# A change to a kernel

A Trainium2 kernel in raw Bass. Each change is traced through the code before it is run; then its result is given, and at the end why.

## The inputs

From the reference program:

~~~python
kernel_name = 'mk_prb_d2_jaxref_r8_cd4c79'
~~~

The reference program's inputs, by name, type and shape:

~~~text
L0_attn_x: float32 [4, 512, 128]
L0_attn_Wq: float32 [512, 128]
L0_attn_Wk: float32 [512, 128]
L0_attn_Wv: float32 [1024, 128]
L0_ffn_gate_w: float32 [128, 8]
L0_ffn_gate_b: float32 [8]
L0_ffn_w1: float32 [8, 128, 512]
L0_ffn_b1: float32 [8, 512]
L0_ffn_w2: float32 [8, 512, 128]
L0_ffn_b2: float32 [8, 128]
L1_attn_Wq: float32 [64, 128]
L1_attn_Wk: float32 [64, 128]
L1_attn_Wphi: float32 [64]
L1_attn_Wy_w: float32 [128, 128]
L1_attn_Wy_b: float32 [128]
L1_attn_We_w: float32 [128, 64]
L1_attn_We_b: float32 [128]
L1_ffn_gate_w: float32 [128, 8]
L1_ffn_gate_b: float32 [8]
L1_ffn_w1: float32 [8, 128, 256]
L1_ffn_b1: float32 [8, 256]
L1_ffn_w2: float32 [8, 128, 256]
L1_ffn_b2: float32 [8, 256]
L1_ffn_wg: float32 [8, 256, 256]
L1_ffn_bg: float32 [8, 256]
L1_ffn_w3: float32 [8, 256, 128]
L1_ffn_b3: float32 [8, 128]
~~~

## The kernel

This version passes the check below. Parts that the changes do not touch are left out, as marked.

~~~python
from contextlib import ExitStack
import math
import concourse.bass as bass
from concourse import mybir
F32 = mybir.dt.float32
BF16 = mybir.dt.bfloat16
F16 = mybir.dt.float16
U32 = mybir.dt.uint32
ALU = mybir.AluOpType
ACT = mybir.ActivationFunctionType
AX = mybir.AxisListType
P = 128
B, N, D = 4, 512, 128
TOK = B * N
NT = TOK // P
TB = N // P
H, R = 8, 64
E = 8
CAP = 80
SLOTS = E * CAP
ST = SLOTS // P
F0 = 512
FT = F0 // P
DFF = 256
GT = DFF // P
A = 64
BLK = 64
PAIRS = BLK // 2
QUADS = 4
GROUPS = PAIRS // QUADS
# ... lines 31 to 37 left out
class Chain:
    def __init__(self, eng, sem, base=0):
        self.eng, self.sem, self.base, self.n = eng, sem, base, 0
    def step(self, ins):
        self.n += 1
        ins.then_inc(self.sem, 1)
# ... lines 44 to 52 left out
    chain.link(dve.reduce_max(top, values, axis=AX.X))
    chain.link(dve.tensor_tensor(tie, values, per_tile(top, E), ALU.is_equal))
    chain.link(dve.tensor_tensor(tie, tie, desc, ALU.mult))
    chain.link(dve.reduce_max(rank, tie, axis=AX.X))
    chain.link(dve.tensor_tensor(mask, desc, per_tile(rank, E), ALU.is_equal))
def norm_scale(dve, chain, x, stats, mv, std, rstd, var_ready, std_ready):
    for t in range(NT):
        chain.step(dve.bn_stats(stats[:, t, :], x[:, t, :]))
    chain.done()
    for t in range(NT):
        chain.step(dve.bn_aggr(mv[:, t, :], stats[:, t, :]))
    chain.done()
    dve.tensor_scalar(std, mv[:, :, 1], LN_EPS, None, ALU.add).then_inc(var_ready, 1)
    dve.wait_ge(std_ready, 1)
    chain.link(dve.reciprocal(rstd, std))
def layers_kernel(nc, x, wqk, wv, gate0_w, gate0_b, w1, b1, w2, b2,
                  a_wq, a_wk, a_phi, a_wy, a_wyb, a_we, a_web,
                  gate1_w, gate1_b, e_w1, e_b1, e_w2, e_b2, e_wg, e_bg, e_w3, e_b3, out):
    g = Memory()
    g.gate0_w, g.gate0_b, g.gate1_w, g.gate1_b = gate0_w, gate0_b, gate1_w, gate1_b
    g.wqk, g.wv, g.w1, g.b1, g.w2, g.b2 = wqk, wv, w1, b1, w2, b2
    g.a_wq, g.a_wk, g.a_phi, g.a_wy, g.a_wyb, g.a_we, g.a_web = a_wq, a_wk, a_phi, a_wy, a_wyb, a_we, a_web
    g.e_w1, g.e_b1, g.e_w2, g.e_b2, g.e_wg, g.e_bg, g.e_w3, g.e_b3 = e_w1, e_b1, e_w2, e_b2, e_wg, e_bg, e_w3, e_b3
    with ExitStack() as ctx:
        def sb(name, shape, dt=F32):
            return ctx.enter_context(nc.sbuf_tensor(name, shape, dt))
# ... lines 79 to 98 stand in the diff
        def take(*shape, dt=F32):
            n = math.prod(shape) * (4 if dt in (F32, U32) else 2) // 4
            v = g.arena[:, g.taken:g.taken + n]
            g.taken += n
            assert g.taken <= 2 * PAIRS * N
            if dt != F32:
                v = v.bitcast(dt)
            if len(shape) == 2:
                v = v.rearrange("p (a b) -> p a b", a=shape[0])
            elif len(shape) == 3:
                v = v.rearrange("p (a b c) -> p a b c", a=shape[0], b=shape[1])
            return v
        g.disp = nc.dram_tensor("disp", (SLOTS, D), F32, kind="Internal").ap()
        g.eout = nc.dram_tensor("eout", (SLOTS, D), F32, kind="Internal").ap()
        g.x_tiles = x.rearrange("b (t p) d -> p (b t) d", p=P)
        g.out_tiles = out.rearrange("b (t p) d -> p (b t) d", p=P)
        g.xn = take(NT, D)
        g.wqk_sb = take(H, P)
        g.wv_sb = take(H * D)
        g.w1_sb = take(E, F0)
        g.w2_sb = take(E, FT, D)
# ... lines 120 to 129 stand in the diff
        def sb(name, shape, dt=F32):
            return ctx.enter_context(nc.sbuf_tensor(name, shape, dt))
        def sem(name):
            return ctx.enter_context(nc.semaphore(name))
        tri = sb("tri", [P, P], BF16)
        ones = sb("ones", [P, P], BF16)
        place0 = sb("place0", [P, NT, E])
        past = sb("past", [P, NT])
        maskb = sb("maskb", [P, NT, E], BF16)
        ex = sb("ex", [P, NT, E])
# ... lines 140 to 145 left out
        scatter_at = sb("scatter_at", [P, NT], U32)
        zeros = sb("zeros", [P, ST * D])
        gw = sb("gw", [P, E])
        psX = ctx.enter_context(nc.psum_tensor("psX", [P, 4, 512], F32))
        psL = ctx.enter_context(nc.psum_tensor("psL", [P, NT, E], F32))
# ... lines 151 to 160 left out
        def _(sp):
            sp.dma_start(g.x1[:], g.x_tiles).then_inc(x_in, 16)
            sp.dma_start(gw[:], g.gate0_w).then_inc(gate_in, 16)
            sp.dma_start(g.gateb[:], g.gate0_b.partition_broadcast(P)).then_inc(gate_in, 16)
# ... lines 165 to 169 left out
            sp.dma_start(g.w1_sb, g.w1.rearrange("e d f -> d e f")).then_inc(w_in, 16)
            sp.dma_start(g.w2_sb.rearrange("p e t d -> p (e t) d"),
                         g.w2.rearrange("e (t p) d -> p (e t) d", p=P)).then_inc(w_in, 16)
            sp.dma_start(g.b1_sb, g.b1).then_inc(w_in, 16)
            sp.dma_start(g.b2_sb[0:1, :, :], g.b2.rearrange("(o e) d -> o e d", o=1)).then_inc(w_in, 16)
# ... lines 175 to 201 left out
        def _(act):
            act.wait_ge(var_ready, 1)
            act.activation(g.std[:], g.std[:], ACT.Sqrt).then_inc(std_ready, 1)
            for c in range(4):
                act.wait_ge(xT_done, c + 1)
                act.activation(g.xnT[:, c * 512:(c + 1) * 512], psX[:, c, :], ACT.Copy).then_inc(xT_kept, 1)
            act.wait_ge(shifted, 1)
            act.activation(ex[:], ex[:], ACT.Exp).then_inc(exp_done, 1)
        @block.vector
        def _(dve):
# ... lines 212 to 222 left out
            dve.tensor_copy(maskb[:], g.mask1[:]).then_inc(mask_ready, 1)
            dve.tensor_tensor(ex[:], g.lg[:], per_tile(g.top[:], E), ALU.subtract).then_inc(shifted, 1)
# ... lines 225 to 240 left out
            dve.tensor_copy(g.gather_at[:], own[:]).then_inc(places, 1)
# ... lines 242 to 250 left out
        def _(pe):
            pe.wait_ge(consts, 6)
            for t in range(NT):
                pe.wait_ge(xn_ready, t + 1)
                ins = pe.transpose(psX[:, t // TB, (t % TB) * P:(t % TB + 1) * P], g.xn[:, t, :], g.ident[:])
                if t % TB == TB - 1:
                    ins.then_inc(xT_done, 1)
            pe.wait_ge(gate_in, 32)
            for t in range(NT):
                if t % TB == 0:
                    pe.wait_ge(xT_kept, t // TB + 1)
                ins = pe.matmul(psL[:, t, :], g.xnT[:, t * P:(t + 1) * P], gw[:], start=True, stop=True)
            ins.then_inc(logits_done, 1)
# ... lines 264 to 268 left out
def first_layer(nc, g, take):
    STEPS = H * TB
    with ExitStack() as ctx:
        def sem(name):
            return ctx.enter_context(nc.semaphore(name))
        xTb = take(N)
        V = take(TB, H * D)
        qT = take(2, N)
        kT = take(2, N)
        ex = take(3, N)
        pT = take(2, TB, N)
        rows = take(ST, D)
# ... lines 281 to 285 left out
        nmax = take(4)
        den = take(4)
        rden = take(4)
        ps = ctx.enter_context(nc.psum_tensor("ps0", [P, 8, 512], F32))
        SB, TBK, PJ, AV = (0, 1, 2), (3, 4), 5, 6
# ... lines 291 to 302 left out
        def _(sp):
            sp.dma_start(rows, g.disp.rearrange("(t p) d -> p t d", p=P)).then_inc(rows_in, 16)
# ... lines 305 to 308 left out
        def _(pool):
            pool.memset(one_row[0:1, :], 1.0).then_inc(prep, 1)
            pool.memset(qT[R:P, :, :], 0.0).then_inc(zeroed, 1)
            pool.memset(kT[R:P, :, :], 0.0).then_inc(zeroed, 1)
            pool.wait_ge(eo_out, 16)
            for t in range(NT):
                pool.indirect_dma_start(
                    g.gathered[:, t, :], None, g.eout,
                    bass.IndirectOffsetOnAxis(ap=g.gather_at[:, t:t + 1], axis=0)).then_inc(gathered_in, 16)
            pool.wait_ge(gathered_in, 16 * NT)
        @block.scalar
        def _(act):
            act.wait_ge(rowsT_done, 1)
            act.activation(rowsT[:, 0:512], ps[:, 0, :], ACT.Copy).then_inc(rowsT_kept, 1)
            act.activation(rowsT[:, 512:SLOTS], ps[:, 1, 0:SLOTS - 512], ACT.Copy).then_inc(rowsT_kept, 1)
            for e in range(E):
# ... lines 325 to 327 left out
                for f in range(FT):
                    act.activation(hT[:, e % 2, f, :], ps[:, 2 + e % 2, f * CAP:(f + 1) * CAP],
                                   ACT.Gelu_apprx_tanh, bias=g.b1_sb[:, e, f:f + 1]).then_inc(h_kept, 1)
            with act.Fori(0, B) as b:
                for j in range(2 * TB):
                    act.wait_ge(v_done, b * 2 * TB + j + 1)
                    if j % 2 == 0:
                        act.activation(V[:, j // 2, 0:512], ps[:, TBK[0], :], ACT.Copy).then_inc(v_kept, 1)
# ... lines 336 to 358 left out
        def _(dve):
# ... lines 360 to 363 left out
            with dve.Fori(0, B) as b:
# ... lines 365 to 372 left out
                def max_step(s):
# ... lines 374 to 376 left out
                    dve.reduce_max(nmax[:, s % 4:s % 4 + 1], ps[:, SB[s % 3], :], axis=AX.X,
                                   negate=True).then_inc(nmax_ready, 1)
# ... lines 379 to 399 left out
        def _(pe):
            pe.wait_ge(rows_in, 16)
            for t in range(ST):
                ins = pe.transpose(ps[:, t // 4, (t % 4) * P:(t % 4 + 1) * P], rows[:, t, :], g.ident[:])
            ins.then_inc(rowsT_done, 1)
            pe.wait_ge(rowsT_kept, 2)
            pe.wait_ge(prep, 1)
            def up(e):
                if e >= 2:
                    pe.wait_ge(h_kept, FT * (e - 1))
                for f in range(FT):
                    ins = pe.matmul(ps[:, 2 + e % 2, f * CAP:(f + 1) * CAP], g.w1_sb[:, e, f * P:(f + 1) * P],
                                    rowsT[:, e * CAP:(e + 1) * CAP], start=True, stop=True)
                ins.then_inc(h_done, 1)
            def down(e):
                pe.wait_ge(h_kept, FT * (e + 1))
                if e >= 2:
                    pe.wait_ge(eo_kept, e - 1)
                pe.matmul(ps[0:CAP, 4 + e % 2, 0:D], one_row[0:1, 0:CAP], g.b2_sb[0:1, e, :], start=True, stop=False)
                for f in range(FT):
                    ins = pe.matmul(ps[0:CAP, 4 + e % 2, 0:D], hT[:, e % 2, f, :], g.w2_sb[:, e, f, :],
                                    start=False, stop=(f == FT - 1))
                ins.then_inc(eo_done, 1)
# ... lines 423 to 429 left out
            pe.sem_inc(o_done, 1)
            with pe.Fori(0, B) as b:
# ... lines 432 to 438 left out
                def project(h):
                    if h >= 1:
                        pe.wait_ge(qk_kept, b * 2 * H + 2 * h)
                    pe.matmul(ps[:, PJ, :], g.wqk_sb[:, h, :], xTb, start=True, stop=True).then_inc(qk_done, 1)
                def scores(s):
                    h, t = s // TB, s % TB
                    if t == 0:
                        pe.wait_ge(qk_kept, b * 2 * H + 2 * (h + 1))
                    if s >= 3:
                        pe.wait_ge(exp_ready, b * STEPS + s - 2)
                    pe.matmul(ps[:, SB[s % 3], :], qT[:, h % 2, t * P:(t + 1) * P], kT[:, h % 2, :],
                              start=True, stop=True).then_inc(s_done, 1)
                def transpose_p(s):
# ... lines 452 to 454 left out
                    for m in range(TB):
                        ins = pe.transpose(ps[:, TBK[s % 2], m * P:(m + 1) * P], ex[:, s % 3, m * P:(m + 1) * P],
                                           g.ident[:])
                    ins.then_inc(pT_done, 1)
                def weigh(h):
                    pe.wait_ge(pT_kept, b * STEPS + (h + 1) * TB)
                    for m in range(TB):
                        ins = pe.matmul(ps[:, AV, :], V[:, m, h * D:(h + 1) * D], pT[:, h % 2, m, :],
                                        start=(h == 0 and m == 0), stop=(h == H - 1 and m == TB - 1))
                    ins.then_inc(av_done, 1)
# ... lines 465 to 478 left out
                for t in range(TB):
                    ins = pe.transpose(ps[:, TBK[0], t * P:(t + 1) * P], oT[:, t * P:(t + 1) * P], g.ident[:])
                ins.then_inc(o_done, 1)
def second_route(nc, g, take):
    with ExitStack() as ctx:
        def sb(name, shape, dt=F32):
            return ctx.enter_context(nc.sbuf_tensor(name, shape, dt))
        def sem(name):
            return ctx.enter_context(nc.semaphore(name))
# ... lines 488 to 495 left out
        psX = ctx.enter_context(nc.psum_tensor("psX1", [P, 4, 512], F32))
        psL = ctx.enter_context(nc.psum_tensor("psL1", [P, NT, E], F32))
# ... lines 498 to 505 left out
        def _(sp):
            sp.dma_start(gw, g.gate1_w).then_inc(gate_in, 16)
            sp.dma_start(g.gateb[:], g.gate1_b.partition_broadcast(P)).then_inc(gate_in, 16)
            sp.dma_start(b3[0:E, :], g.e_b3).then_inc(gate_in, 16)
        @block.scalar
        def _(act):
            act.wait_ge(var_ready, 1)
            act.activation(g.std[:], g.std[:], ACT.Sqrt).then_inc(std_ready, 1)
            for c in range(4):
                act.wait_ge(xT_done, c + 1)
                act.activation(g.xnT[:, c * 512:(c + 1) * 512], psX[:, c, :], ACT.Copy).then_inc(xT_kept, 1)
            act.wait_ge(gap_ready, 1)
            act.activation(p2, p2, ACT.Exp).then_inc(exp_done, 1)
# ... lines 519 to 522 left out
        def _(dve):
# ... lines 524 to 537 left out
            dve.tensor_tensor(p2, top2, g.top[:], ALU.subtract).then_inc(gap_ready, 1)
# ... lines 539 to 544 left out
            dve.tensor_tensor(g.share[:], term, g.mask2[:], ALU.add).then_inc(share_ready, 1)
            for c in range(4):
                dve.wait_ge(b3_done, c + 1)
                xr = g.x1[:, c * TB:(c + 1) * TB, :]
                dve.tensor_tensor(xr, xr, psX[:, c, :].rearrange("p (t d) -> p t d", t=TB), ALU.add).then_inc(b3_added, 1)
        @block.tensor
        def _(pe):
            for t in range(NT):
                pe.wait_ge(xn_ready, t + 1)
                ins = pe.transpose(psX[:, t // TB, (t % TB) * P:(t % TB + 1) * P], xn[:, t, :], g.ident[:])
                if t % TB == TB - 1:
                    ins.then_inc(xT_done, 1)
            pe.wait_ge(gate_in, 48)
            for t in range(NT):
                if t % TB == 0:
                    pe.wait_ge(xT_kept, t // TB + 1)
                ins = pe.matmul(psL[:, t, :], g.xnT[:, t * P:(t + 1) * P], gw, start=True, stop=True)
            ins.then_inc(logits_done, 1)
            pe.wait_ge(share_ready, 1)
            for t in range(NT):
                ins = pe.transpose(psX[0:E, t // TB, (t % TB) * P:(t % TB + 1) * P], g.share[:, t, :], g.ident[:])
            ins.then_inc(shareT_done, 1)
            pe.wait_ge(shareT_kept, 1)
            for t in range(NT):
                ins = pe.matmul(psX[:, t // TB, (t % TB) * P:(t % TB + 1) * P], shareT[0:E, t * P:(t + 1) * P],
                                b3[0:E, :], start=True, stop=True)
                if t % TB == TB - 1:
                    ins.then_inc(b3_done, 1)
def second_layer(nc, g, sb):
    x1, xnT, ident = g.x1, g.xnT, g.ident
    share = g.share[:].rearrange("p t e -> p (t e)")
    MB = TOK // BLK
# ... lines 577 to 579 left out
    BANKS = 3
    DV = D + 1
    with ExitStack() as ctx:
        def sem(name):
            return ctx.enter_context(nc.semaphore(name))
        feat = g.arena[:].rearrange("p (s k n) -> p s k n", s=2, k=PAIRS)
        kT = sb("kT2", [P, TOK])
        q2 = sb("q2", [P, TOK // 2])
        V = sb("V2", [P, NT, DV])
        phi_cols = sb("phi_cols", [P, GROUPS, 32])
        sel = sb("sel", [P, GROUPS, QUADS, P], F16)
        weT = sb("weT", [P, DV])
        bias_out = sb("bias_out", [P, D])
        split_by = sb("split_by", [P, 1])
        eps = sb("eps", [P, 1])
        ex = sb("ex2", [P, 2, N])
        exh = sb("exh", [P, N], F16)
        part = sb("part", [P, N], F16)
        spread = sb("spread", [P, 2, N], F16)
        exT = sb("exT", [P, 2, TB, P])
        nmax = sb("nmax2", [P, 2])
        shift = sb("shift", [P, 2])
        sums = sb("sums", [P, 2, GROUPS, QUADS])
        sumsT = sb("sumsT", [P, 2, P])
        den = sb("den2", [P, 2])
        b1, b2, bg = sb("b1e", [P, GT, E]), sb("b2e", [P, GT, E]), sb("bge", [P, GT, E])
        w1 = sb("w1e", [P, DFF])
# ... lines 607 to 619 stand in the diff
        rho = feat[:, 1, 2, 0:P]
        mask_c = feat[:, 1, 3, 0:QUADS]
        w2_in, c2_made, c2_ready, prep = sem("w2_in"), sem("c2_made"), sem("c2_ready"), sem("prep2")
        pq_done, pq_kept = sem("pq_done"), sem("pq_kept")
        feat_ready, act_feat, e_ready = sem("feat_ready"), sem("act_feat"), sem("e_ready")
        s_done, max_ready, shift_ready = sem("s2_done"), sem("max_ready"), sem("shift_ready")
        ex_ready, exh_ready, split_step, spread_ready = sem("ex_ready"), sem("exh_ready"), sem("split_step"), sem("spread_ready")
        bc_done, reduced, placed = sem("bc_done"), sem("reduced"), sem("placed")
        exT_done, exT_kept = sem("exT_done"), sem("exT_kept")
        o_done, fin_steps, fin_ready, out_done = sem("o2_done"), sem("fin_steps"), sem("fin_ready"), sem("out_done")
        w12_in, wg_in, w3_in = sem("w12_in"), sem("wg_in"), sem("w3_in")
        left_done, right_done, left_kept, z_ready = sem("left_done"), sem("right_done"), sem("left_kept"), sem("z_ready")
        gate_done, s_ready, y_done, y_added = sem("gate_done"), sem("s_ready"), sem("y_done"), sem("y_added")
        act_passed, pool_passed = sem("act_passed"), sem("pool_passed")
        with nc.Block() as block:
            @block.sync
            def _(sp):
                sp.dma_start(wq, g.a_wq).then_inc(w2_in, 16)
                sp.dma_start(wk, g.a_wk).then_inc(w2_in, 16)
# ... lines 639 to 642 left out
                sp.dma_start(weT[:, 0:D], g.a_we).then_inc(w2_in, 16)
# ... lines 644 to 647 left out
            def _(pool):
                pool.memset(sel[:], 0.0).then_inc(c2_made, 1)
                pool.memset(mask_c, 1.0).then_inc(c2_made, 1)
                pool.memset(phi_cols[:], 0.0).then_inc(c2_ready, 1)
                pool.memset(weT[:, D:DV], 0.0).then_inc(c2_ready, 1)
                pool.memset(V[:, :, D:DV], 1.0).then_inc(c2_ready, 1)
# ... lines 654 to 659 left out
                for gg in range(GROUPS):
                    for half in range(2):
                        if half:
                            pool.wait_ge(prep, gg + 1)
                        ins = pool.affine_select(out=v[:, gg], in_=v[:, gg], compare_op=ALU.not_equal, fill=1.0,
                                                 base=-2 * gg - 16 * half, pattern=[[-32, QUADS], [-1, 2], [0, A]],
                                                 channel_multiplier=1)
                        ins.then_inc(c2_ready if half else prep, 1)
                pool.affine_select(out=mask_c, in_=mask_c, compare_op=ALU.is_ge, fill=0.0, base=-16,
                                   pattern=[[-32, QUADS]], channel_multiplier=1).then_inc(c2_made, 1)
                pool.wait_ge(c2_made, 3)
                pool.affine_select(out=mask_c, in_=mask_c, compare_op=ALU.is_ge, fill=0.0, base=31,
                                   pattern=[[32, QUADS]], channel_multiplier=-1).then_inc(c2_ready, 1)
            CONSTS = 7 + GROUPS + 1
            @block.vector
            def _(dve):
                dve.wait_ge(w2_in, 10 * 16)
                dve.wait_ge(c2_ready, CONSTS)
                flat = phi_cols[:].rearrange("p g n -> p (g n)")
                for h in range(2):
                    for d in range(2):
                        at = 16 * d + h
                        col = flat[h * A:(h + 1) * A, at:at + 34 * (GROUPS - 1) + 1:34]
                        dve.tensor_copy(col, phi[h * A:(h + 1) * A, :].to_broadcast([A, GROUPS])).then_inc(pq_kept, 1)
                dve.tensor_reduce(split_by[:], mask_c, axis=AX.X, op=ALU.add, negate=True).then_inc(pq_kept, 1)
# ... lines 685 to 696 stand in the diff
                dve.wait_ge(pq_done, 3 * B + 1)
                dve.tensor_tensor(bias_out[:], ps[:, 6, 0:D], web, ALU.add).then_inc(pq_kept, 1)
            @block.tensor
            def _(pe):
                pe.wait_ge(w2_in, 10 * 16)
                pe.wait_ge(c2_ready, CONSTS)
                for c in range(B):
# ... lines 704 to 718 stand in the diff
            return m + 1, 1 - j, gg - lag + GROUPS, 1
        def makes(late, first, last):
            return not last or (late[1] == 1 and late[3] == 1)
        def slot_parts(m):
            return m // BB, m * PAIRS
        with nc.Block() as block:
            @block.vector
            def _(dve):
                def features(m, j, gg):
                    b, pair0 = slot_parts(m)
                    for c in range(ON_DVE[gg]):
                        dve.tensor_scalar(feat[:, j, QUADS * gg + c, :], kT[:, bass.ds(b * N, N)],
                                          q2[:, bass.ds(pair0 + GROUPS * c + gg, 1)], 0.0,
# ... lines 732 to 738 stand in the diff
                def reduce_pairs(m, j, gg):
                    for c in range(QUADS):
                        k = QUADS * gg + c
                        dve.wait_ge(bc_done, m * PAIRS + k + 1)
                        dve.scalar_tensor_tensor(feat[:, j, k, :], feat[:, j, k, :], 1.0, psB[:, k % BANKS, :],
                                                 ALU.mult, ALU.mult,
                                                 accum_out=sums[:, j, gg, c:c + 1]).then_inc(reduced, 1)
                def finish(m, first=False):
                    n0 = m * 4
                    row = x1[:, bass.ds(m // 2, 1), :].rearrange("p t d -> p (t d)")
                    dve.wait_ge(o_done, m + 1)
                    dve.tensor_scalar(den[:, 0:1], psO[:, D:DV], EPS_DEN * 2.0 ** EX_LIFT, None,
# ... lines 751 to 754 left out
                    dve.tensor_tensor(den[:, 1:2], den[:, 0:1], psO[:, D:DV], ALU.mult).then_inc(fin_steps, 1)
                    dve.wait_ge(fin_steps, n0 + 3)
                    dve.wait_ge(y_added, (m + 1) * TB)
                    dve.scalar_tensor_tensor(row, bias_out[:], den[:, 1:2], row, ALU.mult, ALU.add).then_inc(fin_steps, 1)
                    dve.wait_ge(fin_steps, n0 + 4)
                    dve.scalar_tensor_tensor(row, psO[:, 0:D], den[:, 0:1], row, ALU.mult, ALU.add).then_inc(fin_ready, 1)
                def product(m, f, first=False):
                    dve.wait_ge(right_done, m * GT + f + 1)
# ... lines 763 to 769 stand in the diff
                    if not first:
                        dve.wait_ge(y_added, m * TB)
# ... lines 772 to 778 stand in the diff
                    for j in range(2):
                        m = t * 2 + j
# ... lines 781 to 795 stand in the diff
                                finish(m - 1)
                for n in range(2 * GROUPS - FEATURE_LAG):
                    features(n // GROUPS, n // GROUPS, n % GROUPS)
                    if n == GROUPS + 3:
                        largest(0, 0)
                tile(0, first=True)
                with dve.Fori(1, NT - 1) as t:
                    tile(t)
                tile(NT - 1, last=True)
                add_experts(MB - 1)
                finish(MB - 1)
            @block.scalar
            def _(act):
                def roots(m, j, gg, before=True):
                    b, pair0 = slot_parts(m)
                    if before:
                        act.wait_ge(reduced, m * PAIRS - 2 * PAIRS + QUADS * (gg + 1))
                    if ON_ACT[gg]:
                        act.sem_inc(act_passed, 1)
                    for c in range(ON_DVE[gg], QUADS):
                        act.activation(feat[:, j, QUADS * gg + c, :], kT[:, bass.ds(b * N, N)], ACT.Relu,
                                       bias=q2[:, bass.ds(pair0 + GROUPS * c + gg, 1)]).then_inc(act_feat, 1)
                    act.wait_ge(feat_ready, m * sum(ON_DVE) + sum(ON_DVE[:gg + 1]))
                    if sum(ON_ACT):
                        act.wait_ge(act_feat, m * sum(ON_ACT) + sum(ON_ACT[:gg + 1]))
                    grp = feat[:, j, QUADS * gg:QUADS * (gg + 1), :].rearrange("p k n -> p (k n)")
                    act.activation(grp, grp, ACT.Sqrt, bias=eps[:]).then_inc(e_ready, 1)
                def exponentials(m, j, before=2):
                    act.wait_ge(shift_ready, m + 1)
# ... lines 825 to 834 stand in the diff
                        act.wait_ge(o_done, m - 1)
                    act.activation(exT[:, j, :, j * BLK:(j + 1) * BLK].rearrange("p t (c r) -> p t c r", c=QUADS),
                                   psT.rearrange("p (t c r) -> p t c r", t=TB, c=QUADS)[:, :, :, 0:16],
# ... lines 838 to 862 stand in the diff
                                exponentials(m + 1, 1 - j, before=1 if none else 2)
                            if gg == 5:
                                silu(m, none)
                            late = behind(m, j, gg, FEATURE_LAG)
                            if makes(late, first, last):
                                roots(*late[0:3], before=not (first and late[3] == 1))
                for n in range(2 * GROUPS - FEATURE_LAG):
# ... lines 870 to 875 stand in the diff
                tile(NT - 1, last=True)
            @block.gpsimd
            def _(pool):
                def split(m, j, before=2):
                    pool.wait_ge(exh_ready, m + 1)
                    if before:
                        pool.wait_ge(spread_ready, m)
                    if before == 2:
                        pool.wait_ge(placed, 2 * (m - 1))
                    if before == 2:
                        pool.wait_ge(bc_done, (m - 1) * PAIRS)
                    pool.sem_inc(pool_passed, 1)
                    pool.tensor_scalar(part[:], exh[:], split_by[:], None, ALU.mult).then_inc(split_step, 1)
                    pool.wait_ge(split_step, m + 1)
                    pool.tensor_tensor(spread[:, j, :], part[:], ex[:, j, :], ALU.add).then_inc(spread_ready, 1)
                def place(m, j, last_split, warm=True):
                    pool.wait_ge(reduced, (m + 1) * PAIRS)
                    if warm:
                        pool.wait_ge(o_done, m - 1)
                    v = sumsT[:, j, j * BLK:(j + 1) * BLK].rearrange("p (c g h) -> p g c h", c=QUADS, h=2)
                    for h in range(2):
# ... lines 897 to 900 left out
                        pool.sem_inc(pool_passed, 1)
                        pool.tensor_copy(v[h * A:(h + 1) * A, :, :, h], sums[h * A:(h + 1) * A, j]).then_inc(placed, 1)
                def tile(t, first=False, last=False):
                    for j in range(2):
                        m = t * 2 + j
                        if not (last and j == 1):
                            split(m + 1, 1 - j, before=1 if first and j == 0 else 2)
                        place(m, j, m + 1 if last and j == 1 else m + 2, warm=not first)
                split(0, 0, before=0)
                tile(0, first=True)
                with pool.Fori(1, NT - 1) as t:
                    tile(t)
# ... lines 913 to 922 stand in the diff
                def broadcast(m, j, gg, c, warm=True):
                    k = QUADS * gg + c
                    if warm or k >= BANKS:
                        before = k - BANKS if k >= BANKS else k + PAIRS // BANKS * BANKS - PAIRS
                        before = before - BANKS if before >= 0 and k < BANKS else before
                        pe.wait_ge(reduced, m * PAIRS + before + 1)
                    pe.matmul(psB[:, k % BANKS, :], sel[:, gg, c, :], spread[:, j, :], start=True,
                              stop=True).then_inc(bc_done, 1)
                def transpose_ex(m, j, before=2):
                    pe.wait_ge(ex_ready, m + 1)
                    if before:
                        pe.wait_ge(exT_kept, m)
                    if before == 2:
                        pe.wait_ge(fin_ready, m - 1)
                    for i in range(TB):
                        ins = pe.transpose(psT[:, i * P:(i + 1) * P], ex[:, j, i * P:(i + 1) * P], ident[:])
                    ins.then_inc(exT_done, 1)
                def combine(m, j):
                    b = m // BB
                    pe.wait_ge(placed, 2 * (m + 1))
                    pe.wait_ge(exT_kept, m + 1)
                    for i in range(TB):
                        pe.matmul(psO[:, 0:DV], exT[:, j, i, :],
# ... lines 946 to 1022 stand in the diff
                def load_up(e):
                    sp.dma_start(w1[:], g.e_w1[bass.ds(e, 1), :, :].rearrange("e d f -> (e d) f")).then_inc(w12_in, 16)
                    sp.dma_start(w2[:], g.e_w2[bass.ds(e, 1), :, :].rearrange("e d f -> (e d) f")).then_inc(w12_in, 16)
                def load_gate(e):
                    sp.dma_start(wg[:].rearrange("p (t n) -> p t n", t=GT),
                                 g.e_wg[bass.ds(e, 1), :, :].rearrange("e (t p) n -> p (e t) n", p=P)).then_inc(wg_in, 16)
                def load_down(e):
                    sp.dma_start(w3[:].rearrange("p (t n) -> p t n", t=GT),
                                 g.e_w3[bass.ds(e, 1), :, :].rearrange("e (t p) n -> p (e t) n", p=P)).then_inc(w3_in, 16)
# ... lines 1032 to 1034 left out
                with sp.Fori(1, MB) as u:
                    sp.wait_ge(right_done, u * GT)
                    load_up(u % E)
                    sp.wait_ge(gate_done, u * GT)
# ... lines 1039 to 1041 left out
                for b in range(B):
                    sp.wait_ge(fin_ready, (b + 1) * BB)
                    sp.wait_ge(y_added, (b + 1) * BB * TB)
# ... lines 1045 to 1086 left out
~~~

## The check

Each version is built for the chip and then run in the instruction-level simulator with its race detector on. The run must end, and the outputs must be finite and agree with the reference within bounds. A version can fail by a data race, a semaphore race, a deadlock, NaN or inf, wrong values, a read of memory that it has not written, or a refusal by the build. The simulator fills memory that was never written with NaN and refuses most reads of bytes that still belong to an earlier tile. The race detector takes semaphore waits and drains, with what follows from them, as order. Queue order serves between TensorE's matmuls and transposes, except in the row-tile case below; on another engine it does not order a compute instruction's write after an earlier compute instruction's read, whatever the distance. It also counts as data races, when nothing orders them, two engines on one PSUM bank and 32-partition quadrant, reads included; two matmuls from different row tiles of one tiling mode into one bank and quadrant; and two Pool instructions in which different Q7 cores both read or both write the same 16 partitions, the cores being counted from each operand's start partition. A wait on an engine's compute instruction covers its earlier compute instructions. Most reads of SBUF or PSUM bytes last written under another tensor's name are refused, padding included.

## Change 1, to the kernel above

~~~diff
--- before.py
+++ after.py
@@ -79,20 +79,6 @@
         g.x1 = sb("x1", [P, NT, D])
         g.xnT = sb("xnT", [P, TOK])
         g.ident = sb("ident", [P, P])
-        g.desc = sb("desc", [P, NT, E])
-        g.lg = sb("lg", [P, NT, E])
-        g.tie = sb("tie", [P, NT, E])
-        g.mask1 = sb("mask1", [P, NT, E])
-        g.mask2 = sb("mask2", [P, NT, E])
-        g.top = sb("top", [P, NT])
-        g.rank = sb("rank", [P, NT])
-        g.stats = sb("stats", [P, NT, 6])
-        g.mv = sb("mv", [P, NT, 2])
-        g.std = sb("std", [P, NT])
-        g.rstd = sb("rstd", [P, NT])
-        g.coef = sb("coef", [P, NT])
-        g.gather_at = sb("gather_at", [P, NT], U32)
-        g.gateb = sb("gateb", [P, E])
         g.share = sb("share", [P, NT, E])
         g.arena = sb("arena", [P, 2 * PAIRS * N])
         g.taken = 0
@@ -120,10 +106,27 @@
         g.b1_sb = take(E, FT)
         g.b2_sb = take(E, D)
         g.gathered = take(NT, D)
-        normalise_and_route(nc, g)
-        first_layer(nc, g, take)
-        g.taken = 0
-        second_route(nc, g, take)
+        with ExitStack() as routing:
+            def scratch(name, shape, dt=F32):
+                return routing.enter_context(nc.sbuf_tensor(name, shape, dt))
+            g.desc = scratch("desc", [P, NT, E])
+            g.lg = scratch("lg", [P, NT, E])
+            g.tie = scratch("tie", [P, NT, E])
+            g.mask1 = scratch("mask1", [P, NT, E])
+            g.mask2 = scratch("mask2", [P, NT, E])
+            g.top = scratch("top", [P, NT])
+            g.rank = scratch("rank", [P, NT])
+            g.stats = scratch("stats", [P, NT, 6])
+            g.mv = scratch("mv", [P, NT, 2])
+            g.std = scratch("std", [P, NT])
+            g.rstd = scratch("rstd", [P, NT])
+            g.coef = scratch("coef", [P, NT])
+            g.gather_at = scratch("gather_at", [P, NT], U32)
+            g.gateb = scratch("gateb", [P, E])
+            normalise_and_route(nc, g)
+            first_layer(nc, g, take)
+            g.taken = 0
+            second_route(nc, g, take)
         second_layer(nc, g, sb)
 def normalise_and_route(nc, g):
     with ExitStack() as ctx:
@@ -607,13 +610,13 @@
         w2 = sb("w2e", [P, DFF])
         wg = sb("wge", [P, GT * DFF])
         w3 = sb("w3e", [P, GT * D])
-        left = sb("left", [P, N])
+        left = sb("left", [P, GT, N])
         z = sb("z", [P, GT, N])
         s = sb("s", [P, GT, N])
         ps = ctx.enter_context(nc.psum_tensor("ps2", [P, 8, 512], F32))
-        psS, psB = ps[:, 0:2, :], ps[:, 2:5, :]
+        psS, psB = ps[:, 0, :], ps[:, 2:5, :]
         psT = psO = ps[:, 5, :]
-        psX, psY = ps[:, 6, :], ps[:, 7, :]
+        psX, psY, psZ = ps[:, 6, :], ps[:, 7, :], ps[:, 1, :]
         wq, wk = feat[:, 1, 0, 0:P], feat[:, 1, 0, P:2 * P]
         wy, wyb = feat[:, 1, 0, 2 * P:3 * P], feat[:, 1, 0, 3 * P:4 * P]
         web, phi = feat[:, 1, 1, 0:D], feat[:, 1, 1, D:D + 1]
@@ -685,12 +688,12 @@
                 n = 0
                 for c in range(B):
                     dve.wait_ge(pq_done, 3 * c + 1)
-                    qv = psS[:, 0, :].rearrange("p (n h) -> p n h", h=2)
+                    qv = ps[:, 0, :].rearrange("p (n h) -> p n h", h=2)
                     for h in range(2):
                         dve.tensor_copy(q2[h * A:(h + 1) * A, c * N // 2:(c + 1) * N // 2],
                                         qv[h * A:(h + 1) * A, :, h]).then_inc(pq_kept, 1)
                     dve.wait_ge(pq_done, 3 * c + 2)
-                    dve.tensor_copy(kT[:, c * N:(c + 1) * N], psS[:, 1, :]).then_inc(pq_kept, 1)
+                    dve.tensor_copy(kT[:, c * N:(c + 1) * N], ps[:, 1, :]).then_inc(pq_kept, 1)
                     dve.wait_ge(pq_done, 3 * c + 3)
                     dve.tensor_tensor(V[:, c * TB:(c + 1) * TB, 0:D], ps[:, 2 + c, :].rearrange("p (t d) -> p t d", t=TB),
                                       wyb.unsqueeze(1).to_broadcast([P, TB, D]), ALU.add).then_inc(pq_kept, 1)
@@ -704,15 +707,17 @@
                     if c:
                         pe.wait_ge(pq_kept, 5 + 4 * c)
                     xc = xnT[:, c * N:(c + 1) * N]
-                    pe.matmul(psS[:, 0, :], wq, xc, start=True, stop=True).then_inc(pq_done, 1)
-                    pe.matmul(psS[:, 1, :], wk, xc, start=True, stop=True).then_inc(pq_done, 1)
+                    pe.matmul(ps[:, 0, :], wq, xc, start=True, stop=True).then_inc(pq_done, 1)
+                    pe.matmul(ps[:, 1, :], wk, xc, start=True, stop=True).then_inc(pq_done, 1)
                     for i in range(TB):
                         t = c * TB + i
                         ins = pe.matmul(ps[:, 2 + c, i * D:(i + 1) * D], xnT[:, t * P:(t + 1) * P], wy,
                                         start=True, stop=True)
                     ins.then_inc(pq_done, 1)
                 pe.matmul(ps[:, 6, 0:D], rho[0:A, :], weT[0:A, 0:D], start=True, stop=True).then_inc(pq_done, 1)
-        FEATURE_LAG, SCORE_LAG = 1, 5
+        FEATURE_LAG = 1
+        SCORES_AT = {6: (0, 1, 2), 7: (3,), 0: (4,), 1: (5,), 2: (6,), 3: (7,)}
+        Z_AT, LEFT_AT = (1, 2), (7, 1)
         def behind(m, j, gg, lag):
             if gg >= lag:
                 return m + 2, j, gg - lag, 2
@@ -732,7 +737,7 @@
                                           ALU.add, ALU.max).then_inc(feat_ready, 1)
                 def largest(m, j):
                     dve.wait_ge(s_done, m + 1)
-                    dve.reduce_max(nmax[:, j:j + 1], psS[:, j, :], axis=AX.X, negate=True).then_inc(max_ready, 1)
+                    dve.reduce_max(nmax[:, j:j + 1], psS, axis=AX.X, negate=True).then_inc(max_ready, 1)
                     dve.wait_ge(max_ready, m + 1)
                     dve.tensor_scalar(shift[:, j:j + 1], nmax[:, j:j + 1], EX_LIFT * math.log(2.0), None,
                                       ALU.add).then_inc(shift_ready, 1)
@@ -763,7 +768,7 @@
                     dve.wait_ge(left_kept, m * GT + f + 1)
                     if not first:
                         dve.wait_ge(gate_done, m * GT)
-                    dve.scalar_tensor_tensor(z[:, f, :], psX, b2[:, f, bass.ds(m % E, 1)], left[:],
+                    dve.scalar_tensor_tensor(z[:, f, :], psX, b2[:, f, bass.ds(m % E, 1)], left[:, f, :],
                                              ALU.add, ALU.mult).then_inc(z_ready, 1)
                 def add_experts(m, first=False):
                     dve.wait_ge(y_done, m + 1)
@@ -772,7 +777,7 @@
                         dve.wait_ge(fin_ready, m)
                     for i in range(TB):
                         row = x1[:, bass.ds(m // E * TB + i, 1), :].rearrange("p t d -> p (t d)")
-                        dve.scalar_tensor_tensor(row, psX[:, i * D:(i + 1) * D],
+                        dve.scalar_tensor_tensor(row, psY[:, i * D:(i + 1) * D],
                                                  share[:, bass.ds(m // E * (TB * E) + i * E + m % E, 1)], row,
                                                  ALU.mult, ALU.add).then_inc(y_added, 1)
                 def tile(t, first=False, last=False):
@@ -781,15 +786,15 @@
                         none = first and j == 0
                         for gg in range(GROUPS):
                             reduce_pairs(m, j, gg)
+                            if gg == Z_AT[0] or gg == Z_AT[1]:
+                                product(m, gg - Z_AT[0], none)
                             late = behind(m, j, gg, FEATURE_LAG)
                             if makes(late, first, last):
                                 if not (first and late[3] == 1):
                                     dve.wait_ge(reduced, (late[0] - 2) * PAIRS + QUADS * (late[2] + 1))
                                 features(*late[0:3])
-                            if gg == 0 and not none:
+                            if gg == 4 and not none:
                                 add_experts(m - 1, first)
-                            if gg == 1 or gg == 2:
-                                product(m, gg - 1, none)
                             if gg == 4 and not (last and j == 1):
                                 largest(m + 1, 1 - j)
                             if gg == 6 and not none:
@@ -825,10 +830,10 @@
                     if before == 2:
                         act.wait_ge(exT_done, m - 1)
                         act.wait_ge(spread_ready, m - 1)
-                    act.activation(ex[:, j, :], psS[:, j, :], ACT.Exp, bias=shift[:, j:j + 1]).then_inc(ex_ready, 1)
+                    act.activation(ex[:, j, :], psS, ACT.Exp, bias=shift[:, j:j + 1]).then_inc(ex_ready, 1)
                     if before:
                         act.wait_ge(split_step, m)
-                    act.activation(exh[:], psS[:, j, :], ACT.Exp, bias=shift[:, j:j + 1]).then_inc(exh_ready, 1)
+                    act.activation(exh[:], psS, ACT.Exp, bias=shift[:, j:j + 1]).then_inc(exh_ready, 1)
                 def keep_exT(m, j, warm=True):
                     act.wait_ge(exT_done, m + 1)
                     if warm:
@@ -838,25 +843,27 @@
                                    ACT.Copy).then_inc(exT_kept, 1)
                 def keep_left(m, f, first=False):
                     act.wait_ge(left_done, m * GT + f + 1)
-                    if not (first and f == 0):
-                        act.wait_ge(z_ready, m * GT + f)
+                    if not first:
+                        act.wait_ge(z_ready, m * GT - GT + f + 1)
                     act.sem_inc(act_passed, 1)
-                    act.activation(left[:], psY, ACT.Identity, bias=b1[:, f, bass.ds(m % E, 1)]).then_inc(left_kept, 1)
+                    act.activation(left[:, f, :], psY, ACT.Identity, bias=b1[:, f, bass.ds(m % E, 1)]).then_inc(left_kept, 1)
                 def silu(m, first=False):
-                    act.wait_ge(gate_done, (m + 1) * GT)
                     if not first:
                         act.wait_ge(y_done, m)
-                    act.sem_inc(act_passed, 1)
                     for f in range(GT):
-                        act.activation(s[:, f, :], (psY, psX)[f], ACT.Silu,
+                        act.wait_ge(gate_done, m * GT + f + 1)
+                        act.sem_inc(act_passed, 1)
+                        act.activation(s[:, f, :], (psZ, psX)[f], ACT.Silu,
                                        bias=bg[:, f, bass.ds(m % E, 1)]).then_inc(s_ready, 1)
                 def tile(t, first=False, last=False):
                     for j in range(2):
                         m = t * 2 + j
                         none = first and j == 0
                         for gg in range(GROUPS):
-                            if gg == 0 or gg == 2:
-                                keep_left(m, gg // 2, none)
+                            if gg == LEFT_AT[0] and not (last and j == 1):
+                                keep_left(m + 1, 0)
+                            if gg == LEFT_AT[1]:
+                                keep_left(m, 1, none)
                             if gg == 1:
                                 keep_exT(m, j, warm=not first)
                             if gg == 5 and not (last and j == 1):
@@ -870,6 +877,7 @@
                     roots(n // GROUPS, n // GROUPS, n % GROUPS, before=False)
                     if n == GROUPS + 3:
                         exponentials(0, 0, before=0)
+                keep_left(0, 0, first=True)
                 tile(0, first=True)
                 with act.Fori(1, NT - 1) as t:
                     tile(t)
@@ -913,10 +921,12 @@
                 tile(NT - 1, last=True)
             @block.tensor
             def _(pe):
-                def scores(m, j, gg):
+                def scores(m, j, gg, first=False):
                     pe.wait_ge(e_ready, m * GROUPS + gg + 1)
+                    if gg == 0 and not first:
+                        pe.wait_ge(exh_ready, m)
                     for c in range(QUADS):
-                        ins = pe.matmul(psS[32 * c:32 * (c + 1), j, :], phi_cols[:, gg, :],
+                        ins = pe.matmul(psS[32 * c:32 * (c + 1), :], phi_cols[:, gg, :],
                                         feat[:, j, QUADS * gg + c, :], start=(gg == 0), stop=(gg == GROUPS - 1))
                     if gg == GROUPS - 1:
                         ins.then_inc(s_done, 1)
@@ -946,77 +956,86 @@
                                   V[:, bass.ds(b * TB + i, 1), :].rearrange("p t d -> p (t d)"),
                                   start=(i == 0), stop=False)
                     pe.matmul(psO[:, 0:DV], sumsT[:, j, :], weT[:], start=False, stop=True).then_inc(o_done, 1)
-                def left_right(m, f, which, first=False):
-                    rows = xnT[:, bass.ds(m // E * N, N)]
-                    if which == 0:
-                        if f == 0:
-                            pe.wait_ge(w12_in, (m + 1) * 32)
-                            if not first:
-                                pe.wait_ge(s_ready, m * GT)
-                        else:
-                            pe.wait_ge(left_kept, m * GT + 1)
-                        pe.matmul(psY, w1[:, f * P:(f + 1) * P], rows, start=True, stop=True).then_inc(left_done, 1)
+                def left_product(m, f, first=0):
+                    if f == 0:
+                        pe.wait_ge(w12_in, (m + 1) * 32)
+                        if first < 2:
+                            pe.wait_ge(left_kept, m * GT)
+                        if first < 1:
+                            pe.wait_ge(y_added, (m - 1) * TB)
                     else:
-                        if f:
-                            pe.wait_ge(z_ready, m * GT + 1)
-                        elif not first:
-                            pe.wait_ge(y_added, m * TB)
-                        pe.matmul(psX, w2[:, f * P:(f + 1) * P], rows, start=True, stop=True).then_inc(right_done, 1)
+                        pe.wait_ge(left_kept, m * GT + 1)
+                    pe.matmul(psY, w1[:, f * P:(f + 1) * P], xnT[:, bass.ds(m // E * N, N)], start=True,
+                              stop=True).then_inc(left_done, 1)
+                def right_product(m, f, first=0):
+                    if f:
+                        pe.wait_ge(z_ready, m * GT + 1)
+                    elif first < 2:
+                        pe.wait_ge(s_ready, m * GT)
+                    pe.matmul(psX, w2[:, f * P:(f + 1) * P], xnT[:, bass.ds(m // E * N, N)], start=True,
+                              stop=True).then_inc(right_done, 1)
                 def gate(m, f, half):
                     if half == 0 and f == 0:
                         pe.wait_ge(z_ready, (m + 1) * GT)
                         pe.wait_ge(wg_in, (m + 1) * 16)
-                    ins = pe.matmul((psY, psX)[f], wg[:, half * DFF + f * P:half * DFF + (f + 1) * P], z[:, half, :],
+                    ins = pe.matmul((psZ, psX)[f], wg[:, half * DFF + f * P:half * DFF + (f + 1) * P], z[:, half, :],
                                     start=(half == 0), stop=(half == 1))
                     if half:
                         ins.then_inc(gate_done, 1)
-                def down(m, half):
+                def down(m, half, last=False):
                     if half == 0:
                         pe.wait_ge(s_ready, (m + 1) * GT)
                         pe.wait_ge(w3_in, (m + 1) * 16)
+                        if not last:
+                            pe.wait_ge(left_kept, (m + 2) * GT)
                     for i in (2 * half, 2 * half + 1):
                         for f in range(GT):
-                            ins = pe.matmul(psX[:, i * D:(i + 1) * D], s[:, f, i * P:(i + 1) * P],
+                            ins = pe.matmul(psY[:, i * D:(i + 1) * D], s[:, f, i * P:(i + 1) * P],
                                             w3[:, f * D:(f + 1) * D], start=(f == 0), stop=(f == GT - 1))
                     if half:
                         ins.then_inc(y_done, 1)
-                def expert_step(m, gg, half, first):
-                    if gg == 1:
-                        left_right(m, half, 1 - half, first)
-                    elif gg == 2 and half == 0:
-                        left_right(m, 1, 1)
-                    elif 3 <= gg < 5:
-                        gate(m, gg - 3, half)
-                    elif gg == 7:
-                        down(m, half)
                 def tile(t, first=False, last=False):
                     for j in range(2):
                         m = t * 2 + j
-                        none = first and j == 0
+                        none, final = first and j == 0, last and j == 1
+                        work = {
+                            (0, 1): lambda: transpose_ex(m, j, before=0 if none else 1 if first else 2),
+                            (0, 3): lambda: left_product(m, 1),
+                            (2, 0): lambda: right_product(m, 1),
+                            (2, 3): lambda: none or down(m - 1, 0),
+                            (3, 1): lambda: none or down(m - 1, 1),
+                            (3, 3): lambda: gate(m, 0, 0),
+                            (4, 1): lambda: gate(m, 0, 1),
+                            (4, 3): lambda: gate(m, 1, 0),
+                            (5, 1): lambda: gate(m, 1, 1),
+                            (5, 3): lambda: none or combine(m - 1, 1 - j),
+                            (6, 1): lambda: final or left_product(m + 1, 0, first=1 if none else 0),
+                            (7, 1): lambda: final or right_product(m + 1, 0),
+                        }
                         pe.wait_ge(spread_ready, m + 1)
                         for gg in range(GROUPS):
-                            broadcast(m, j, gg, 0, warm=not none)
-                            expert_step(m, gg, 0, none)
-                            broadcast(m, j, gg, 1, warm=not none)
-                            expert_step(m, gg, 1, none)
-                            broadcast(m, j, gg, 2, warm=not none)
-                            late = behind(m, j, gg, SCORE_LAG)
-                            if makes(late, first, last):
-                                scores(*late[0:3])
-                            broadcast(m, j, gg, 3, warm=not none)
-                            if gg == 0:
-                                transpose_ex(m, j, before=0 if none else 1 if first else 2)
-                            if gg == 5 and not none:
-                                combine(m - 1, 1 - j)
-                            if gg == 7 and not (last and j == 1):
-                                left_right(m + 1, 0, 0)
-                for n in range(2 * GROUPS - SCORE_LAG):
-                    scores(n // GROUPS, n // GROUPS, n % GROUPS)
-                left_right(0, 0, 0, first=True)
+                            for c in range(QUADS):
+                                broadcast(m, j, gg, c, warm=not none)
+                                if (gg, c) in work:
+                                    work[gg, c]()
+                                if c == 2:
+                                    for k in SCORES_AT.get(gg, ()):
+                                        if gg >= 6 and not last:
+                                            scores(m + 2, j, k)
+                                        elif gg < 6 and not final:
+                                            scores(m + 1, 1 - j, k)
+                for gg in range(GROUPS):
+                    scores(0, 0, gg, first=True)
+                left_product(0, 0, first=2)
+                right_product(0, 0, first=2)
+                for gg in SCORES_AT[6] + SCORES_AT[7]:
+                    scores(1, 1, gg)
                 tile(0, first=True)
                 with pe.Fori(1, NT - 1) as t:
                     tile(t)
                 tile(NT - 1, last=True)
+                down(MB - 1, 0, last=True)
+                down(MB - 1, 1)
                 combine(MB - 1, 1)
             @block.sync
             def _(sp):
~~~

### Trace

1. The diff, in order.
   - Fourteen routing tensors move from the outer stack to `routing`, which closes before `second_layer`.
   - `left` grows to [P, GT, N].
   - `psS` becomes bank 0 only; `psZ` is bank 1. `psB` stays 2-4, `psT`/`psO` 5, `psX` 6, `psY` 7.
   - The setup copies and matmuls name `ps[:, 0]` and `ps[:, 1]` directly.
   - `SCORE_LAG` gives way to `SCORES_AT`; `Z_AT` and `LEFT_AT` appear.
   - `largest` and the two Exps read `psS`.
   - `product` reads `left[:, f]`; `add_experts` reads `psY` and moves from gg 0 to gg 4.
   - `keep_left` gets new waits and places (gg 7 for m+1, gg 1 for m). `silu` waits per f and reads `psZ`/`psX`.
   - PE: `scores` waits `exh_ready`; `left_right` splits in two; `gate` uses `psZ`; `down` writes `psY` one tile later; a `work` table places everything.

2. SBUF space. The scratch tensors hold 5·512 + 6·64 + 384 + 128 + 32 = 3488 bytes per partition. `left` adds 2048. The second layer's total falls, and the routing phase is as large as before. Could the new owners of freed bytes be read unwritten? The visible second-layer names are g.x1, g.xnT, g.ident and g.share, all kept outside `routing`. `left` is written by `keep_left` before `product`. The initialisation of `exT` and `sumsT` is in lines left out.

3. Single `psS`. In tile m, PE issues scores(m+2, 0..2) at gg 6 and k=3 at gg 7; tile m+1 issues k=4..7 at gg 0..3. Does scores(m+2, 0) overwrite scores(m+1) before it is read? It waits `exh_ready >= m+2`, which covers both Exps of m+1, and these follow `shift_ready`, hence `largest`. In the prologue, scores(1) waits `exh_ready >= 1`, met by exponentials(0). Every quadrant is a separate zero region and the groups do not interleave in bank 0. Closed by that wait.

4. Supply for the scores. ACT's roots(m+2, k) sits at gg k+1 of tile m, so k=0..2 exist by gg 3. Scores(m+1, 7) at PE gg 3 needs roots(m+1, 7), at ACT gg 0. `largest` at gg 4 and Exp at gg 5 follow. No cycle.

5. `psX`. right_product(m, 0) in tile m-1 at (7,1) waits `s_ready >= 2m`, so silu(m-1, 1) has read bank 6. right_product(m, 1) waits `z_ready >= 2m+1`. gate(m, 1) follows `z_ready >= 2m+2`. Each reader is covered.

6. `psZ`. gate(m, 0, 0) writes bank 1; silu(m-1, 0) was covered by the same `s_ready >= 2m`. The group spans (3,3) to (4,1) with nothing else in the bank.

7. `psY`. left_product(m, 1) waits `left_kept >= 2m+1`. down(m-1) waits `left_kept >= 2(m+1)`. left_product(m+1, 0) waits `y_added >= 4m`, the four adds of expert m-1 included. For m=0 `first=1` skips that, and no add exists yet.

8. `left`. keep_left(m+1, 0) waits `z_ready >= 2m+1`, after product(m, 0). keep_left(m, 1) waits `z_ready >= 2m`, after product(m-1, 1). Both halves are protected.

9. Weights. load_up(u) waits `right_done >= 2u`; left_product(u-1, 1) precedes right_product(u-1, 1) on PE, so w1 and w2 have been read. left_product(u+1, 0) at (6,1) needs load_up(u+1). The wait before load_down is in lines left out; if it is on down(u-1), that is done at (3,1) of tile u, earlier than (6,1).

10. Bank 5, shared by `psT` and `psO`. In tile m, transpose_ex(m) at (0,1) fills it; ACT's keep_exT(m) reads it; combine(m-1) at (5,3) overwrites it. Which wait puts keep_exT(m) before combine(m-1)? Inside combine, with its argument m-1, the waits are `placed >= 2m` and `exT_kept >= m`. The m-th `exT_kept` increment belongs to keep_exT(m-1). keep_exT(m) makes count m+1, so this wait does not cover it.

11. Is there an indirect order? ACT at gg 1 now runs keep_left(m, 1), then keep_exT(m), then roots(m+2, 0). Every PE wait in tile m up to (5,3):
   - `spread_ready >= m+1`, `ex_ready >= m+1`: ACT work of tile m-1.
   - `e_ready` for scores(m+1, 4..7): at most roots(m+1, 7), ACT gg 0 of tile m, ahead of keep_exT(m).
   - `left_kept >= 2m+1` and `2(m+1)`: at latest keep_left(m, 1), issued just ahead of keep_exT(m).
   - `z_ready` up to 2m+2: DVE products, which wait `left_kept`, again at latest keep_left(m, 1).
   - `reduced`: DVE reductions, whose own waits are on `bc_done`; add_experts waits `y_done` and `fin_ready` of earlier work; `largest` waits `s_done`.
   - `s_ready >= 2m`: silu(m-1).
   - `placed >= 2m`: Pool, after `reduced` and an older `o_done`.
   - `w3_in`, `wg_in`: loads gated by earlier PE progress.
   None reaches past keep_exT(m) on ACT.

12. What ordered them before? keep_left(m, 1) stood at ACT gg 2, after keep_exT(m); product(m, 1) waited on it, and gate(m, 0, 0) waited `z_ready >= 2(m+1)`. Also scores(m+2, 0) at gg 5, c=2 needed roots(m+2, 0), which follows keep_exT(m). The diff moves keep_left to gg 1 ahead of keep_exT, and moves those scores to gg 6, after combine. Both chains are gone.

13. Concrete case, m=1: combine(0, 0) waits `exT_kept >= 1` and `placed >= 2`. ACT may still be reading ps bank 5 for keep_exT(1, 1), whose increment is number 2. PE writes columns 0..128 on all four quadrants of that bank. This is a write after read across engines, and also two engines on one bank and quadrant. The Trainium skill says the hardware does not arbitrate such a collision. In time the ACT copy probably finishes about four groups earlier, so values may well come out right; the race rests on missing order.

14. Remaining places. transpose_ex(m) still waits `fin_ready >= m-1`, so finish(m-2) has read bank 5. The final down(31) waits `s_ready` and `w3_in`, and keep_left(31, 1) is ordered through z and silu. combine(31) follows `exT_kept >= 32`. No wait cycle shows.

15. Weighing. Stalls, space and expert values look sound on the printed lines. The unordered pair keep_exT(m) and combine(m-1) recurs in every tile from m=1. The forecast is a data race on PSUM bank 5, first met at combine(0) in tile 1.

Verdict before the run: it fails with a data race (chance of passing: 8 in 100).

### Result

The version failed with a data race.

~~~text
PsumBankConflict: PSUM bank conflict (core 0): PE WRITE(ps2) and the earlier Activation READ(ps2) both use PSUM bank 5, partitions 0-31, and nothing orders them: the earlier instruction is Activation instruction #395 and engine PE is only synchronized with Activation instructions through #394.
Prior Instruction I-3680 : ACT Activation wait:S[exT_done]>=2 out=[dt.float32@exT_set+576:[[1024, 128], [128, 4], [1, 64]]] in=[dt.float32@ps2_set+2560:[[4096, 128], [32, 16], [1, 16]], 0, 1, 0] func=ActivationFunctionType.Copy  update:S[exT_kept]++1
Current Instruction I-4644 :  PE Matmult wait:S[exT_kept]>=1 out=[dt.float32@ps2_set+2560:[[4096, 128], [1, 129]]] in=[dt.float32@V2_set:[[2064, 128], [1, 129]], dt.float32@exT_set:[[1024, 128], [1, 128]]] start_tensor_calc=True stop_tensor_calc=False tile_size=(128, 128) tile_position=(0, 0) 
~~~

## Trying a fix

Steps 10 to 13 found this fault. The message's PE matmul waiting `exT_kept>=1` is combine(0, 0); ACT instruction #395, waiting `exT_done>=2`, is keep_exT(1, 1). Both use bank 5 and PE is synchronized only through #394. A repair can make combine in a tile wait for that tile's copy, one count more; the closing call has no later copy.

~~~diff
--- before.py
+++ after.py
@@ -948,8 +948,8 @@
                         ins = pe.transpose(psT[:, i * P:(i + 1) * P], ex[:, j, i * P:(i + 1) * P], ident[:])
                     ins.then_inc(exT_done, 1)
-                def combine(m, j):
+                def combine(m, j, copies=2):
                     b = m // BB
                     pe.wait_ge(placed, 2 * (m + 1))
-                    pe.wait_ge(exT_kept, m + 1)
+                    pe.wait_ge(exT_kept, m + copies)
                     for i in range(TB):
                         pe.matmul(psO[:, 0:DV], exT[:, j, i, :],
@@ -1037,5 +1037,5 @@
                 down(MB - 1, 0, last=True)
                 down(MB - 1, 1)
-                combine(MB - 1, 1)
+                combine(MB - 1, 1, copies=1)
             @block.sync
             def _(sp):
~~~

combine(m-1) now waits `exT_kept >= m+1`, which counts keep_exT(m), so bank 5 has been read before the matmuls overwrite it. The closing call waits for 32, the last count there is. A new cycle is the risk, but keep_exT(m) needs only transpose_ex(m) and left_product(m, 1) of this tile, both issued before (5,3), and older work. Two engines' walks over banks 0, 1, 6 and 7 show no second gap; left-out lines may hide one. Chance of passing: 87 in 100.

The patched version passed the check.

The run confirms that one more `exT_kept` count orders bank 5 in every tile, without deadlock; the patched version was not run on a chip. The patch cures the fault and gives up only `combine` running ahead of the copy. The forecast's "needs only `transpose_ex(m)` and `left_product(m, 1)` of this tile" is false: `roots(m+1, 7)`, ahead on ACT, needs this tile's `features(m+1, 7)`, after group 0's broadcasts, also issued before (5,3).

## Why change 1 failed

The rule is in the Trainium skill's PSUM page: two engines on one bank and quadrant need a semaphore, because the hardware does not arbitrate and colliding reads mostly return wrong data. Before the change the lower count was covered indirectly, by `keep_left(m, 1)` through `z_ready` and by the scores' need of a later `roots`. A chip is exposed if ACT lags; whether the two overlap in practice was not run.

The trace in hindsight. Steps 10 to 13 decided it, and #394 against #395 agrees with step 11's finding; put exactly, no wait reaches `keep_exT(m)`. Step 11's list of every PE wait leaves out `exT_kept >= m` and `fin_ready >= m-1` in `transpose_ex(m)`; both reach only older work, so its finding stands. Step 2's list of visible names leaves out `g.arena`, which also stays outside `routing`. The scratch sum recounts to 3488 bytes and `left` adds 2048. Step 9 rested on a left-out wait before `load_down`, and step 2 on left-out initialisation; the patched version, which differs from the failing one only in the `exT_kept` wait, shows no fault there in the simulator. Step 13's "probably finishes about four groups earlier" is a timing guess, not run.

To carry over. When a change reorders work on one engine or moves when another consumes it, list every reuse of a shared PSUM bank and check that a wait, direct or through other engines, still reaches the other engine's last access; here a too-low `exT_kept` count had been covered only by `keep_left` and `scores` standing where they did.
